# A change to a kernel

A Trainium2 kernel in raw Bass. Each change is traced through the code before it is run; then its result is given, and at the end why.

## The kernel

This version passes the check below. Parts that the changes do not touch are left out, as marked.

~~~python
import math
import concourse.bass as bass
from concourse import mybir
from contextlib import ExitStack
F32 = mybir.dt.float32
BF16 = mybir.dt.bfloat16
ALU = mybir.AluOpType
ACT = mybir.ActivationFunctionType
AX = mybir.AxisListType
B, T, D, HEADS = 4, 512, 512, 16
P = 128
C = D // P
NG = 4
DH = D // HEADS
TAPS = B
PAD = TAPS - 1
TP = T + PAD
TB = T // P
NI = C * B
EPS = 1e-6
NS = C * B
R_COND, R_GN, R_B3, R_BES, R_BEH, R_BN, R_GQ, R_GK, NR = 0, 4, 5, 6, 7, 8, 9, 10, 11
def build(nc, x, vec, w_emb, w_qk, w_v, w_out, w_rz, w_n, w_hh, b_rz, out):
    with ExitStack() as ctx:
        def sb(name, shape, dt=F32):
            return ctx.enter_context(nc.sbuf_tensor(name, shape, dt))
        def sem(name):
            return ctx.enter_context(nc.semaphore(name))
        ps = ctx.enter_context(nc.psum_tensor("ps", [P, 8 * 512], F32))
        bank = [ps[:, 512 * i:512 * i + 512] for i in range(8)]
        whh = sb("whh", [P, C, 3 * D])
        seq = sb("seq", [P, NI, TP])
        vecT = sb("vecT", [P, C, NR])
        ident = sb("ident", [P, P])
        arena = sb("arena", [P, 36608])
        def at(first, n):
            return arena[:, first:first + n]
        used = [0]
        def take(n):
            used[0] += n
            return at(used[0] - n, n)
        w_all = take(C * 3 * D)
        wqk = w_all[:, 0:8 * D].rearrange("p (c s k n) -> p c s k n", c=C, s=2, k=C)
        wv = w_all[:, 8 * D:12 * D].rearrange("p (k n) -> p k n", k=C)
        wout = take(C * D).rearrange("p (k n) -> p k n", k=C)
# ... lines 46 to 55 left out
        NPT = 3
# ... lines 57 to 59 left out
        oT = take(2 * C * T).rearrange("p (a c t) -> p a c t", a=2, c=C)
# ... lines 61 to 75 left out
        seq_cb = seq[:].rearrange("p (c b) t -> p c b t", c=C)
        s_apart = sem("s_apart")
        s_whh, s_wih, s_brz = sem("s_whh"), sem("s_wih"), sem("s_brz")
        PQ, PK, SS, OB = 4, 5, 6, 7
        l_vec, l_emb, l_v, l_out = sem("l_vec"), sem("l_emb"), sem("l_v"), sem("l_out")
        l_x = [sem(f"l_x{b}") for b in range(B)]
        l_qk = [sem(f"l_qk{c}") for c in range(C)]
        d_const, g_const = sem("d_const"), sem("g_const")
        p_emb, d_turn, d_mod, d_wout = sem("p_emb"), sem("d_turn"), sem("d_mod"), sem("d_wout")
        a_xsq, p_xs, a_rx, d_xn, g_xn = sem("a_xsq"), sem("p_xs"), sem("a_rx"), sem("d_xn"), sem("g_xn")
        p_proj, a_raw, a_sq = [[sem(f"{n}_{s}") for s in "qk"] for n in ("p_proj", "a_raw", "a_sq")]
        p_norm, a_ln, a_rn, d_n = [[sem(f"{n}_{s}") for s in "qk"] for n in ("p_norm", "a_ln", "a_rn", "d_n")]
        p_v, a_v, p_out, d_out = sem("p_v"), sem("a_v"), sem("p_out"), sem("d_out")
        p_s, d_max, d_top, p_top, a_top = sem("p_s"), sem("d_max"), sem("d_top"), sem("p_top"), sem("a_top")
# ... lines 90 to 95 stand in the diff
            return n >= 4 and n % 4 < 2
        def v_of(n, i):
            return n // 4 + 1, 2 * (n % 2) + i
        def out_of(n, i):
            return n // 4 - 1, 2 * (n % 2) + i
        def has_x(n):
            return n in (1, 5, 9)
        with nc.Block() as block:
            @block.sync
            def _(e):
                e.dma_start(vecT[:].rearrange("p c r -> p (c r)"), vec).then_inc(l_vec, 16)
                e.dma_start(seq_cb[:, :, 0, PAD:TP], x[:, :, 0, :]).then_inc(l_x[0], 16)
                for c in range(2):
                    e.dma_start(wqk[:, c].rearrange("p s k n -> p (s k n)"), w_qk[:, c, :]).then_inc(l_qk[c], 16)
                e.dma_start(wv.rearrange("p k n -> p (k n)"), w_v).then_inc(l_v, 16)
                for c in range(2, C):
                    e.dma_start(wqk[:, c].rearrange("p s k n -> p (s k n)"), w_qk[:, c, :]).then_inc(l_qk[c], 16)
                e.dma_start(seq_cb[:, :, 1, PAD:TP], x[:, :, 1, :]).then_inc(l_x[1], 16)
                e.dma_start(wout.rearrange("p k n -> p (k n)"), w_out).then_inc(l_out, 16)
# ... lines 115 to 127 stand in the diff
                    e.wait_ge(sem_, n)
                    e.sem_inc(s_apart, 1)
                def add_shift(b):
                    for c in range(C):
                        wait(d_xn, C * b + c + 1)
                        e.tensor_scalar(xnT[:, c], xnT[:, c], modT[:, 1, c, b:b + 1], 0.0, ALU.add, ALU.add
                                        ).then_inc(g_xn, 1)
                def add_first(n):
                    wait(a_exp, 8 * n + 4)
                    if n:
                        wait(p_sum, n)
                    e.tensor_tensor(acc, pT[:, (4 * n) % NPT], pT[:, (4 * n + 1) % NPT], ALU.add).then_inc(g_acc, 1)
                def add_third(n):
                    wait(g_acc, 2 * n + 1)
                    wait(a_exp, 8 * n + 6)
                    e.tensor_tensor(acc, acc, pT[:, (4 * n + 2) % NPT], ALU.add).then_inc(g_acc, 1)
                e.memset(ident[:], 0.0).then_inc(g_const, 1)
                wait(g_const, 1)
                e.affine_select(out=ident[:], in_=ident[:], compare_op=ALU.not_equal, fill=1.0, base=0,
                                pattern=[[-1, P]], channel_multiplier=1).then_inc(g_const, 1)
                e.memset(seq[:, :, 0:PAD], 0.0).then_inc(g_const, 1)
                add_shift(0)
                for n in range(NS):
                    add_first(n)
                    if has_x(n):
                        add_shift(n // 4 + 1)
                    add_third(n)
            @block.scalar
            def _(e):
                def squares_x(b):
# ... lines 158 to 160 left out
                    for c in range(C):
                        e.activation(xsq[:, c], seq_cb[:, c, b, PAD:TP], ACT.Square).then_inc(a_xsq, 1)
                def rms_x(b):
# ... lines 164 to 166 left out
                    e.activation(rxb, bank[SS], ACT.Ln, bias=eps[:], scale=1.0 / D).then_inc(a_rx, 1)
                    e.wait_ge(a_rx, 2 * b + 1)
                    e.activation(rxb, rxb, ACT.Exp, scale=-0.5).then_inc(a_rx, 1)
                def keep(s, n):
                    e.wait_ge(p_proj[s], n + 1)
                    if n:
                        e.wait_ge(d_n[s], n)
                    e.activation(raw[:, s], bank[PQ + s], ACT.Copy).then_inc(a_raw[s], 1)
                    if n:
                        e.wait_ge(p_norm[s], n)
                    e.activation(sqb[:, s], bank[PQ + s], ACT.Square).then_inc(a_sq[s], 1)
                def rms(s, n):
                    e.wait_ge(p_norm[s], n + 1)
                    e.activation(rnb[:, s], bank[SS], ACT.Ln, bias=eps[:], scale=1.0 / DH).then_inc(a_ln[s], 1)
# ... lines 181 to 191 left out
                def exponentials(n, j):
                    i = 4 * n + j
                    if i >= NPT:
                        e.wait_ge(p_pv, i - NPT + 1)
# ... lines 196 to 200 left out
                    for h in range(2):
                        e.wait_ge(p_st, 2 * i + h + 1)
                        e.activation(pT[:, i % NPT, 2 * h:2 * h + 2].rearrange("p g t -> p (g t)"),
                                     ps[:, 1024 * h:1024 * h + 1024], ACT.Exp).then_inc(a_exp, 1)
                def invert(n):
                    e.wait_ge(p_sum, n + 1)
                    if n:
                        e.wait_ge(d_o, n)
                    e.activation(rsum, bank[SS], ACT.Ln).then_inc(a_lsum, 1)
# ... lines 210 to 228 left out
                for n in range(NS):
# ... lines 230 to 237 left out
                    if n + 2 < NS:
# ... lines 239 to 242 left out
                    if n + 2 < NS:
                        keep(1, n + 2)
                        rms(0, n + 2)
                    exponentials(n, 2)
                    if n + 2 < NS:
                        rms(1, n + 2)
                    if has_v(n):
# ... lines 250 to 255 stand in the diff
                    e.wait_ge(a_rx, 2 * b + 2)
                    if b:
                        for s in range(2):
                            e.wait_ge(p_proj[s], C * b)
                        e.wait_ge(p_v, TB * b)
                    for c in range(C):
                        e.scalar_tensor_tensor(xnT[:, c], seq_cb[:, c, b, PAD:TP], modT[:, 0, c, b:b + 1], rxb,
                                               ALU.mult, ALU.mult).then_inc(d_xn, 1)
                def norm(s, n):
                    g = (gqs[:], vecT[:, 0, R_GK:R_GK + 1])[s]
# ... lines 266 to 268 left out
                    e.scalar_tensor_tensor((qT, kT)[s][:, n % 3], raw[:, s], g, rnb[:, s], ALU.mult, ALU.mult
                                           ).then_inc(d_n[s], 1)
# ... lines 271 to 286 left out
                def heads_out(n):
                    b, c = divmod(n, C)
                    e.wait_ge(a_rsum, n + 1)
                    if b >= 2:
                        e.wait_ge(p_out, C * (b - 1))
                    e.tensor_tensor(oT[:, b % 2, c], bank[OB], rsum, ALU.mult).then_inc(d_o, 1)
                def add_out(n, i):
                    b, c = out_of(n, i)
# ... lines 295 to 300 stand in the diff
                e.memset(ones_h[:], 1.0).then_inc(k, 1)
                e.memset(bank[PQ][:, 0:256], 0.0).then_inc(k, 1)
                e.memset(onesb[:], 0.0).then_inc(k, 1)
                e.memset(top_h[:], 0.0).then_inc(k, 1)
                e.wait_ge(k, 6)
                for g in range(NG):
                    q = slice(32 * g, 32 * g + 32)
# ... lines 308 to 311 left out
                e.tensor_scalar(gqs[:], vecT[:, 0, R_GQ:R_GQ + 1], float(DH) ** -0.5, None, ALU.mult).then_inc(k, 1)
                e.wait_ge(p_emb, 1)
                e.transpose(sT[:], bank[PQ][:, 0:256].rearrange("p (q c i) -> p q c i", q=2, c=C)).then_inc(d_turn, 1)
# ... lines 315 to 319 left out
                e.scalar_tensor_tensor(modT[:, 0], modT[:, 0], 1.0, vecT[:, :, R_GN:R_GN + 1].broadcast_to([P, C, B]),
                                       ALU.add, ALU.mult).then_inc(d_mod, 1)
# ... lines 322 to 333 left out
                for c in range(C):
                    d = wout[:, c, P * c:P * c + P]
                    e.tensor_tensor(d, d, ident[:], ALU.add).then_inc(d_wout, 1)
                for s in range(2):
                    for c in range(C):
                        e.tensor_copy(tap[:, :, B * c:B * c + B, s], vecT[:, c, 0:TAPS].rearrange("p (k a) -> p k a", a=1)
                                      .broadcast_to([P, TAPS, B]))
                        e.tensor_copy(b3x[:, B * c:B * c + B, s], vecT[:, c, R_B3:R_B3 + 1].broadcast_to([P, B]))
                for n in range(NS):
                    if n + 1 < NS:
                        maxima(n + 1, 0)
                    if has_out(n - 1):
                        add_out(n - 1, 1)
                    if n:
# ... lines 348 to 358 stand in the diff
                    if n + 2 < NS:
# ... lines 360 to 369 stand in the diff
                    for g in range(NG):
                        rows = slice(32 * g, 32 * g + 32)
                        last = e.matmul(dst[rows], w[:, rows], v, start=start, stop=stop)
                    return last
                def sums_x(b):
# ... lines 375 to 378 left out
                    for k in range(C):
                        e.wait_ge(a_xsq, C * b + k + 1)
                        product(bank[SS], ones[:], xsq[:, k], k == 0, k == C - 1).then_inc(p_xs, 1)
                def project(s, n, chunks):
                    b, c = divmod(n, C)
                    for k in chunks:
# ... lines 385 to 390 left out
                        last = product(bank[PQ + s], wqk[:, c, s, k], xnT[:, k], k == 0, k == C - 1)
                        if k == C - 1:
                            last.then_inc(p_proj[s], 1)
                def free(e, m, i, n):
                    if m >= -2 and has_v(m):
                        b, t = v_of(m, i)
                        e.wait_ge(a_v, TB * b + t + 1)
                    elif has_out(m):
                        b, c = out_of(m, i)
                        e.wait_ge(d_out, C * b + c + 1)
                    elif n >= 1:
                        e.wait_ge(a_sq[i], n)
                def norm(s, n):
# ... lines 404 to 416 left out
                    product(bank[SS], onesb[:], sqb[:, s], True, True).then_inc(p_norm[s], 1)
                def value_tile(n, i, chunks):
                    b, t = v_of(n, i)
                    for k in chunks:
# ... lines 421 to 424 left out
                        last = product(bank[PQ + i], xnT[:, k, P * t:P * t + P], wv[:, k], k == 0, k == C - 1)
                        if k == C - 1:
                            last.then_inc(p_v, 1)
                def out_tile(n, i, chunks):
                    b, c = out_of(n, i)
                    for k in chunks:
                        if k == 0:
                            if b == 0 and c == 0:
                                e.wait_ge(d_wout, C)
                            if c == 0:
                                e.wait_ge(d_o, C * b + C)
                            if n + 2 < NS:
                                e.wait_ge(a_sq[i], n + 3)
                            else:
                                free(e, 13 if n == NS else n - 1, i, 0)
                        last = product(bank[PQ + i], wout[:, k, P * c:P * c + P], oT[:, b % 2, k], k == 0, k == C - 1)
                        if k == C - 1:
                            last.then_inc(p_out, 1)
                def tile_x(n, i, chunks):
                    if has_v(n):
                        value_tile(n, i, chunks)
                    elif has_out(n):
                        out_tile(n, i, chunks)
                def scores(n, j):
                    if j == 0:
                        for s in range(2):
                            e.wait_ge(d_n[s], n + 1)
                    if n > 1 or (n and j):
                        e.wait_ge(a_exp, 8 * (n - 1) + 2 * j)
                    elif n or j:
                        e.wait_ge(d_max, 8 * n + 2 * j)
                    for g in range(NG):
# ... lines 457 to 462 stand in the diff
                    else:
                        e.wait_ge(a_lsum, n - 1)
                    e.wait_ge(d_top, n + 1)
                    for t in range(TB):
                        last = product(bank[SS][:, P * t:P * t + P], top_h[:, t], ident_h[:], True, True)
                    last.then_inc(p_top, 1)
                def shifted(n, j):
                    if j == 0:
                        e.wait_ge(a_top, n + 1)
                    if n + 1 == NS:
                        e.wait_ge(a_exp, 8 * n + 2 * j)
                    for g in range(NG):
                        if g % 2 == 0 and n + 1 < NS:
                            e.wait_ge(d_max, 8 * (n + 1) + 2 * j + g // 2 + 1)
                        q = slice(32 * g, 32 * g + 32)
                        e.matmul(bank[g], kT[q, n % 3, P * j:P * j + P], qT[q, n % 3], start=True, stop=False)
                    for g in range(NG):
                        q = slice(32 * g, 32 * g + 32)
                        last = e.matmul(bank[g], ones_h[q, :], mT[q, :], start=False, stop=True)
                        if g % 2:
                            last.then_inc(p_st, 1)
                def weigh(n, j):
                    b, c = divmod(n, C)
                    i = 4 * n + j
                    if j == 0:
                        e.wait_ge(a_v, TB * b + TB)
                        if n:
                            e.wait_ge(d_o, n)
                    e.wait_ge(a_exp, 2 * i + 2)
                    for g in range(NG):
                        h = slice(P * c + 32 * g, P * c + 32 * g + 32)
                        last = e.matmul(bank[OB][32 * g:32 * g + 32], v_nat[:, b % 2, j, h], pT[:, i % NPT, g],
                                        start=j == 0, stop=j == TB - 1)
                    last.then_inc(p_pv, 1)
                def sums(n):
                    e.wait_ge(a_top, min(n + 2, NS))
                    e.wait_ge(g_acc, 2 * n + 2)
                    for last_block in range(2):
                        src = pT[:, (4 * n + 3) % NPT] if last_block else acc
                        for g in range(NG):
                            last = e.matmul(bank[SS][32 * g:32 * g + 32], ones[:, 0:32], src[:, g], start=not last_block,
                                            stop=bool(last_block))
                    last.then_inc(p_sum, 1)
# ... lines 506 to 508 left out
                for k in range(C):
                    for G in range(NG):
                        last = e.matmul(bank[PQ][32 * G:32 * G + B, 0:256], vecT[:, k, 0:B], wemb[:, k, :, G, :],
                                        start=k == 0, stop=k == C - 1)
                last.then_inc(p_emb, 1)
# ... lines 514 to 523 left out
                scores(0, 0)
                project(1, 1, range(C))
                scores(0, 1)
                norm(0, 1)
                value_tile(-1, 0, range(C))
                scores(0, 2)
                norm(1, 1)
# ... lines 531 to 537 stand in the diff
                    if n:
                        weigh(n - 1, 3)
                        sums(n - 1)
                    shifted(n, 0)
                    if ahead:
                        project(0, n + 2, range(0, 3))
                    if more:
                        scores(n + 1, 1)
                    if ahead:
                        project(0, n + 2, range(3, 4))
                    weigh(n, 0)
# ... lines 549 to 561 left out
                    shifted(n, 2)
# ... lines 563 to 565 left out
                    if more:
                        scores(n + 1, 3)
                    tile_x(n, 0, range(3, 4))
                    weigh(n, 2)
                    tile_x(n, 1, range(0, 1))
                    shifted(n, 3)
# ... lines 572 to 659 stand in the diff
                return v
            if len(shape) == 3:
                return v.rearrange("p (a b) -> p a b", a=shape[1])
            return v.rearrange("p (a b c) -> p a b c", a=shape[1], b=shape[2])
        NH = NI // 2
# ... lines 665 to 670 left out
        z_d0 = tile([P, 2, HS])
        zero = tile([P, P])
        prd = tile([P, 2, TAPS * NI * 2])
        blk = tile([P, 2, P])
# ... lines 675 to 681 stand in the diff
        N_CLEAR = 9
        TILE_BLOCKS = B * 2 * NG + C * B
        def h_of(u, h):
            return hb[:, u, h, 0:HS].rearrange("p (i s) -> p i s", s=3)[:, :, 2]
        POOL_OPS = 9
        s_store = sem("out_store")
        stores = [(P * i, P) for i in range(TB - 1)] + [(T - P, 64), (T - 64, 32), (T - 32, 32)]
# ... lines 689 to 700 stand in the diff
                def bring_moving(q, k):
                    tile_, i = q // TILE_BLOCKS + 1, q % TILE_BLOCKS
                    if i < B * 2 * NG:
                        j = i % (2 * NG)
                        src = wrz[:, k, P * j:P * j + P]
                    else:
                        src = seq[:, B * k + i % B, PAD + P * tile_:PAD + P * tile_ + P]
                    e.dma_start(moving[:, k, :], src).then_inc(s_moving[k], 16)
# ... lines 709 to 716 stand in the diff
                    bring_moving(0, k)
                first = 2 * HALF
                for tile_ in range(TB - 1):
                    for i in range(TILE_BLOCKS):
                        q = tile_ * TILE_BLOCKS + i
                        for k in range(C):
                            if q + 1 < (TB - 1) * TILE_BLOCKS:
                                e.wait_ge(st["s_part"], C * q + k + 1)
                                bring_moving(q + 1, k)
                        if i < B * 2 * NG:
                            b, j = divmod(i, 2 * NG)
                            e.wait_ge(st["s_taken"], q + 2)
                            e.dma_start(gi_d[b, P * (tile_ + 1):P * (tile_ + 2), j, :], blk[:, j % 2]).then_inc(s_kept[j % 2], 16)
# ... lines 730 to 744 left out
                e.wait_ge(st["s_seed_z"], 2 * T)
                e.sem_inc(s_ring[0], 16 * NG)
# ... lines 747 to 750 left out
            def _(e):
                def step(t, u):
                    half = (e.snap(2 * t + 1), e.snap(2 * t + 2))
                    h4 = e.snap(2 * t + 4)
                    now = e.snap(t + PAD)
                    def turn_rn(h):
                        e.wait_ge(st["s_rn"], half[h])
# ... lines 758 to 760 left out
                    def turn_z(h):
                        e.wait_ge(st["s_z"], half[h])
# ... lines 763 to 765 left out
                    def scan_n(h):
                        e.wait_ge(st["s_sig"], half[h])
                        e.tensor_tensor_scan(pre[:, h], r_d0[:, h], trn[:, h, 1, 0:2 * NH], 0.0,
                                             ALU.mult, ALU.add).then_inc(st["s_pre"], 1)
                    def scan_h(h):
                        e.wait_ge(st["s_tanh"], half[h])
# ... lines 772 to 783 left out
                    e.tensor_tensor(x_now, x_now,
                                    hb[:, 1 - u, :, 0:HS].rearrange("p h (b c s) -> p h c b s", c=2, s=3)[:, :, :, :, 2],
                                    ALU.add).then_inc(st["s_x3"], 1)
# ... lines 787 to 791 left out
                def take_n(c, b, first, count):
                    e.wait_ge(st["s_part"], e.snap(count * C))
                    e.tensor_scalar(gate_of(c)[:, bass.ds(b, 1), first:first + P],
                                    bank[FB][:, 0:P].rearrange("p (a t) -> p a t", a=1), vecT[:, c, R_BN:R_BN + 1], None,
                                    ALU.add).then_inc(st["s_taken"], 1)
# ... lines 797 to 803 left out
                for h in range(2):
                    e.tensor_copy(h_of(0, h).rearrange("p (b c) -> p b c", b=B),
                                  vecT[:, 2 * h:2 * h + 2, 0:B].rearrange("p c b -> p b c")).then_inc(c, 1)
# ... lines 807 to 809 left out
                for tile_ in range(TB):
                    first = P * tile_
                    if tile_ + 1 < TB:
                        done = TILE_BLOCKS * tile_
# ... lines 814 to 821 left out
                        for c in range(C):
                            with e.Fori(0, B) as b:
                                for v in range(2):
                                    step(b * 2 + (first + 64 + 8 * c + v), v)
                                take_n(c, b, first + P, e.snap(b + (done + 2 * NG * B + B * c + 1)))
                        first += 96
                    with e.Fori(0, (P * (tile_ + 1) - first) // 2) as it:
                        for v in range(2):
                            step(it * 2 + (first + v), v)
            @block.scalar
            def _(e):
                e.wait_ge(st["s_clear"], N_CLEAR)
                e.preload_act_table_set("sigmoid_and_others")
                n_in = trn[:, :, 1, 0:2 * NH].rearrange("p h (i s) -> p h i s", s=2)[:, :, :, 1]
                def bring(t):
# ... lines 837 to 843 stand in the diff
                e.wait_ge(st["s_open"], 1)
                e.wait_ge(s_ring[0], 16 * NG)
                for h in range(2):
                    seed_rn(h, 0)
# ... lines 848 to 850 left out
                with e.Fori(0, T // RING) as it:
                    for v in range(RING):
                        u = v % 2
                        t = it * RING + v
                        s = (v + 1) % RING
                        half = (e.snap(2 * t + 1), e.snap(2 * t + 2))
# ... lines 857 to 867 left out
                        def new(h):
                            e.wait_ge(st["s_pre"], half[h])
# ... lines 870 to 872 left out
                        if s % HALF == 0:
                            e.wait_ge(s_ring[s // HALF], (it + (1 if s else 2)) * (16 * NG))
# ... lines 875 to 886 left out
            def _(e):
                wv = whh[:].rearrange("p c (q G n) -> p c q G n", q=3, G=NG)
                def step(t, u):
                    half = (e.snap(2 * t + 1), e.snap(2 * t + 2))
                    def products(dst, gates, h, k2):
                        n = len(range(3)[gates]) * 64
                        for k in (2 * k2, 2 * k2 + 1):
                            hv = h_of(u, k // 2).rearrange("p (b c) -> p b c", c=2)[:, :, k % 2]
                            for G in range(NG):
                                last = e.matmul(bank[dst[h]][32 * G:32 * G + B, 0:n], hv,
# ... lines 897 to 914 left out
                def part(stationary, chunks, q):
                    if 0 in chunks:
                        e.wait_ge(st["s_taken"], e.snap(q + 1))
                    for k in chunks:
                        e.wait_ge(s_moving[k], e.snap(q * 16 + 16))
                        for g in range(NG):
                            last = e.matmul(bank[FB][32 * g:32 * g + 32, 0:P], stationary(k, g), moving[:, k, :],
# ... lines 922 to 924 left out
                for b in RN + RZ:
                    for G in range(NG):
                        last = e.matmul(bank[b][32 * G:32 * G + B, 0:P], zero[:, 0:B], zero, start=True, stop=True)
                last.then_inc(st["s_open"], 1)
                for tile_ in range(TB):
                    first = P * tile_
                    if tile_ + 1 < TB:
                        done, rows = TILE_BLOCKS * tile_, PAD + P * (tile_ + 1)
# ... lines 933 to 949 left out
            def _(e):
                e.wait_ge(st["s_clear"], N_CLEAR)
                s = st["s_pool"]
                def wait(sem_, n):
                    e.wait_ge(sem_, n)
                    e.sem_inc(s_apart, 1)
                with e.Fori(0, T // 2) as it:
                    t = e.snap(it * 2)
                    t3 = e.snap(it * 2 + PAD)
                    wait(st["s_x3"], it * 2 + 2)
                    def conv(src, n):
                        for k in range(TAPS):
                            w = 2 * NI
                            last = e.tensor_tensor(prd[:, 0, w * k:w * k + w].rearrange("p (i s) -> p i s", s=2),
                                                   tap[:, k], src[:, :, bass.ds(t + k, 2)], ALU.mult)
                        last.then_inc(s, 1)
                        wait(s, it * POOL_OPS + n)
                        e.tensor_tensor(prd[:, 1, 0:64], prd[:, 0, 0:64], prd[:, 0, 64:128], ALU.add).then_inc(s, 1)
                        wait(s, it * POOL_OPS + n + 1)
                        e.tensor_tensor(prd[:, 1, 64:96], prd[:, 1, 0:32], prd[:, 1, 32:64], ALU.add).then_inc(s, 1)
                        wait(s, it * POOL_OPS + n + 2)
                    part = prd[:, 1, 64:96].rearrange("p (i s) -> p i s", s=2)
                    conv(seq, 1)
                    e.tensor_tensor(seq2[:, :, bass.ds(t3, 2)], seq[:, :, bass.ds(t3, 2)], part, ALU.add).then_inc(s, 1)
                    wait(s, it * POOL_OPS + 4)
                    conv(seq2, 5)
                    e.tensor_tensor(prd[:, 1, 96:128].rearrange("p (i s) -> p i s", s=2), part, b3x[:], ALU.add).then_inc(s, 1)
                    wait(s, it * POOL_OPS + 8)
                    e.tensor_tensor(seq[:, :, bass.ds(t, 2)], seq2[:, :, bass.ds(t3, 2)],
                                    prd[:, 1, 96:128].rearrange("p (i s) -> p i s", s=2), ALU.add).then_inc(s, 1)
                    wait(s, it * POOL_OPS + 9)
_INS = ['x', 'cond_2048', 'L0_cond_W_emb', 'L0_cond_b_emb', 'L0_cond_g_norm', 'L0_cond_W_qkv', 'L0_cond_g_q',
        'L0_cond_g_k', 'L0_cond_W_out', 'L1_cond_W_ih', 'L1_cond_W_hh', 'L1_cond_b_ih', 'L1_cond_b_hh', 'L3_cond_b']
def kernel(**inputs):
# ... lines 984 to 987 left out
    def rows(w):
# ... lines 989 to 995 left out
    def by_head(g):
        return np.broadcast_to(np.tile(g, NG)[:, None], (P, C))
# ... lines 998 to 1024 left out
~~~

## The check

Each version is built for the chip and then run in the instruction-level simulator with its race detector on. The run must end, and the outputs must be finite and agree with the reference within bounds. A version can fail by a data race, a semaphore race, a deadlock, NaN or inf, wrong values, a read of memory that it has not written, or a refusal by the build. The simulator fills memory that was never written with NaN and refuses most reads of bytes that still belong to an earlier tile.

## Change 1, to the kernel above

~~~diff
--- before.py
+++ after.py
@@ -90,6 +90,32 @@
         d_hi = sem("d_hi")
         p_st, a_exp, p_pv, g_acc = sem("p_st"), sem("a_exp"), sem("p_pv"), sem("g_acc")
         p_sum, a_lsum, a_rsum, d_o = sem("p_sum"), sem("a_lsum"), sem("a_rsum"), sem("d_o")
+        wrz = at(0, 8 * D).rearrange("p (k n) -> p k n", k=C)
+        wn = at(8 * D, 4 * D).rearrange("p (k n) -> p k n", k=C)
+        n_early = at(8192, C * 3 * P).rearrange("p (c b t) -> p c b t", c=C, b=3)
+        gi_n = at(9728, NI * (T + 1)).rearrange("p (i t) -> p i t", i=NI)
+        bias_rz = at(18432, 2 * D)
+        bias_hh = at(19456, 2 * D)
+        stg = (at(20992, 2 * D), at(22016, 2 * D), at(20992, 2 * D), at(6144, 2 * D))
+        SLOT, RING, HALF = 384, 16, 8
+        ring = at(19456, RING * SLOT).rearrange("p (s n) -> p s n", s=RING)
+        gi_d = nc.dram_tensor("gi_d", (B, T, 2 * NG, P), F32).ap()
+        s_wn, g_bias, g_sum, g_clear, s_bhn = sem("s_wn"), sem("g_bias"), sem("g_sum"), sem("g_clear"), sem("s_bhn")
+        g_unit, g_take, g_last, g_n = sem("g_unit"), sem("g_take"), sem("g_last"), sem("g_n")
+        g_store = [sem(f"g_store{b}") for b in range(B)]
+        s_ring = [sem("s_ring0"), sem("s_ring1")]
+        UNIT = (("n", 0), ("n", 1), (0, 0), (0, 1), ("n", 2), (1, 0), (1, 1), ("n", 3), (2, 0), (2, 1))
+        FINAL = (PQ, PK, 0, 1)
+        def broadcast(v):
+            return v.rearrange("(a n) -> a n", a=1).broadcast_to([P, v.shape[0]])
+        def gate_of(c):
+            return gi_n.rearrange("p (h b c) t -> p h c b t", h=2, c=2)[:, c // 2, c % 2]
+        def load_ring(e, half, first):
+            slots = slice(HALF * half, HALF * half + HALF)
+            for g in range(NG):
+                e.dma_start(ring[32 * g:32 * g + B, slots, 0:2 * P],
+                            gi_d[:, first:first + HALF, 2 * g:2 * g + 2, :].rearrange("b t q n -> b t (q n)")
+                            ).then_inc(s_ring[half], 16)
         def has_v(n):
             return n < 0 or (n % 4 >= 2 and n // 4 + 1 < B)
         def has_out(n):
@@ -115,13 +141,32 @@
                 for b in range(2, B):
                     e.dma_start(seq_cb[:, :, b, PAD:TP], x[:, :, b, :]).then_inc(l_x[b], 16)
                 e.dma_start(whh[:].rearrange("p k n -> p (k n)"), w_hh).then_inc(s_whh, 16)
+                e.wait_ge(p_v, TB * B)
+                e.dma_start(w_all[:, 8 * D:12 * D], w_n).then_inc(s_wn, 16)
                 for s in range(2):
                     e.wait_ge(p_proj[s], NS)
-                e.wait_ge(p_v, TB * B)
                 e.dma_start(w_all[:, 0:8 * D], w_rz).then_inc(s_wih, 16)
-                e.dma_start(w_all[:, 8 * D:12 * D], w_n).then_inc(s_wih, 16)
+                for s in range(2):
+                    e.wait_ge(d_n[s], NS)
+                e.dma_start(bias_rz, broadcast(b_rz[0:2 * D])).then_inc(g_bias, 16)
+                e.dma_start(bias_hh, broadcast(b_rz[2 * D:4 * D])).then_inc(g_bias, 16)
+                for b in range(B):
+                    if b + 1 < B:
+                        e.wait_ge(g_take, UNIT.index((b, 1)) + 1)
+                    else:
+                        e.wait_ge(g_clear, 1)
+                        for g in range(NG):
+                            v = b_rz[4 * D + P * g:4 * D + P * g + P]
+                            e.dma_start(ring[32 * g:32 * g + B, :, 2 * P:SLOT],
+                                        v.rearrange("(a s n) -> a s n", a=1, s=1).broadcast_to([B, RING, P])).then_inc(s_bhn, 16)
+                        e.wait_ge(g_take, len(UNIT) + 2)
+                    e.dma_start(gi_d[b, 0:P].rearrange("t j n -> t (j n)"), stg[b]).then_inc(g_store[b], 16)
+                for b in range(B):
+                    e.wait_ge(g_store[b], 16)
+                for half in range(2):
+                    load_ring(e, half, HALF * half)
+                e.wait_ge(s_bhn, NG * 16)
                 e.wait_ge(s_whh, 16)
-                e.wait_ge(s_wih, 32)
             @block.gpsimd
             def _(e):
                 def wait(sem_, n):
@@ -250,6 +295,15 @@
                         values(n, 0)
                     exponentials(n, 3)
                 invert(NS - 1)
+                e.preload_act_table_set("sigmoid_and_others")
+                e.wait_ge(p_pv, 4 * NS)
+                e.wait_ge(g_take, UNIT.index(("n", C - 1)) + 1)
+                for c in range(C):
+                    e.activation(gate_of(c)[:, 0:3, 0:P], n_early[:, c], ACT.Identity, bias=vecT[:, c, R_BN:R_BN + 1])
+                for c in range(C):
+                    e.wait_ge(g_n, c + 1)
+                    e.activation(gate_of(c)[:, 3, 0:P], bank[SS][:, P * c:P * c + P], ACT.Identity,
+                                 bias=vecT[:, c, R_BN:R_BN + 1])
             @block.vector
             def _(e):
                 def scale_x(b):
@@ -295,6 +349,21 @@
                     e.wait_ge(p_out, C * b + c + 1)
                     e.tensor_tensor(seq_cb[:, c, b, PAD:TP], seq_cb[:, c, b, PAD:TP], bank[PQ + i], ALU.add
                                     ).then_inc(d_out, 1)
+                def take(u):
+                    e.wait_ge(g_unit, u + 1)
+                    b, q = UNIT[u]
+                    if b == "n":
+                        e.tensor_copy(n_early[:, q].rearrange("p b t -> p (b t)"), bank[PQ + u % 2][:, 0:3 * P]
+                                      ).then_inc(g_take, 1)
+                    else:
+                        if b == 2 and q == 0:
+                            e.wait_ge(g_store[0], 16)
+                        part = slice(D * q, D * q + D)
+                        e.tensor_tensor(stg[b][:, part], bank[PQ + u % 2], bias_rz[:, part], ALU.add).then_inc(g_take, 1)
+                def sum_biases():
+                    e.wait_ge(g_bias, 32)
+                    e.tensor_tensor(bias_rz, bias_rz, bias_hh, ALU.add).then_inc(g_sum, 1)
+                    e.wait_ge(g_sum, 1)
                 k = d_const
                 e.memset(eps[:], EPS).then_inc(k, 1)
                 e.memset(ones[:], 1.0).then_inc(k, 1)
@@ -348,11 +417,17 @@
                         heads_out(n - 1)
                     if n + 1 < NS:
                         maxima(n + 1, 1)
+                        if n + 2 == NS:
+                            take(0)
                         maxima(n + 1, 2)
                     if n + 2 < NS:
                         norm(0, n + 2)
                     if has_x(n):
                         scale_x(n // 4 + 1)
+                    if n + 2 == NS:
+                        take(1)
+                        sum_biases()
+                        take(2)
                     if n + 1 < NS:
                         maxima(n + 1, 3)
                         split(n + 1)
@@ -360,10 +435,23 @@
                         norm(1, n + 2)
                     if has_out(n):
                         add_out(n, 0)
+                for u in range(3, len(UNIT)):
+                    take(u)
                 heads_out(NS - 1)
-                for n in (NS, NS + 1):
-                    for i in range(2):
-                        add_out(n, i)
+                for b in range(B - 1):
+                    e.wait_ge(g_store[b], 16)
+                e.wait_ge(d_o, NS)
+                e.memset(ring.rearrange("p s n -> p (s n)"), 0.0).then_inc(g_clear, 1)
+                for c in range(C):
+                    e.wait_ge(p_out, C * (B - 1) + c + 1)
+                    e.tensor_tensor(seq_cb[:, c, B - 1, PAD:TP], seq_cb[:, c, B - 1, PAD:TP], bank[FINAL[c]], ALU.add
+                                    ).then_inc(d_out, 1)
+                for q in range(2):
+                    part = slice(D * q, D * q + D)
+                    e.wait_ge(g_last, q + 1)
+                    e.tensor_tensor(stg[B - 1][:, part], bank[2 + q], bias_rz[:, part], ALU.add).then_inc(g_take, 1)
+                e.wait_ge(p_pv, 4 * NS)
+                e.memset(gi_n[:, :, T], 0.0)
             @block.tensor
             def _(e):
                 def product(dst, w, v, start, stop):
@@ -457,6 +545,50 @@
                         q = slice(32 * g, 32 * g + 32)
                         last = e.matmul(bank[g], qT[q, n % 3, P * j:P * j + P], kT[q, n % 3], start=True, stop=True)
                     last.then_inc(p_s, 1)
+                def gates(first, last):
+                    rows = slice(PAD, PAD + P)
+                    for p in range(first, last):
+                        u, k = divmod(p, C)
+                        b, q = UNIT[u]
+                        if u == 0 and k == 0:
+                            e.wait_ge(s_wn, 16)
+                            e.wait_ge(d_out, C * (B - 1))
+                        if u == 2 and k == 0:
+                            e.wait_ge(s_wih, 16)
+                        if u >= 2 and k == 0:
+                            e.wait_ge(g_take, u - 1)
+                        if b == "n":
+                            done = product(bank[PQ + u % 2][:, 0:3 * P], wn[:, k, P * q:P * q + P], seq[:, B * k:B * k + 3, rows],
+                                           k == 0, k == C - 1)
+                        else:
+                            done = product(bank[PQ + u % 2], seq[:, B * k + b, rows], wrz[:, k, D * q:D * q + D],
+                                           k == 0, k == C - 1)
+                        if k == C - 1:
+                            done.then_inc(g_unit, 1)
+                def out_last(c, chunks):
+                    for k in chunks:
+                        if k == 0 and c < 2:
+                            e.wait_ge(g_take, len(UNIT) - 1 + c)
+                        if k == 0 and c >= 2:
+                            e.wait_ge(a_exp, 8 * NS)
+                        if k == C - 1:
+                            e.wait_ge(d_o, NS)
+                        done = product(bank[FINAL[c]], wout[:, k, P * c:P * c + P], oT[:, (B - 1) % 2, k], k == 0, k == C - 1)
+                    if C - 1 in chunks:
+                        done.then_inc(p_out, 1)
+                def gates_last():
+                    rows = slice(PAD, PAD + P)
+                    for q in range(2):
+                        for k in range(C):
+                            if q == 0:
+                                e.wait_ge(d_out, C * (B - 1) + k + 1)
+                            done = product(bank[2 + q], seq[:, B * k + B - 1, rows], wrz[:, k, D * q:D * q + D], k == 0, k == C - 1)
+                        done.then_inc(g_last, 1)
+                    for c in range(C):
+                        for k in range(C):
+                            done = product(bank[SS][:, P * c:P * c + P], wn[:, k, P * c:P * c + P], seq[:, B * k + B - 1, rows],
+                                           k == 0, k == C - 1)
+                        done.then_inc(g_n, 1)
                 def turn_tops(n):
                     if n + 1 < NS:
                         e.wait_ge(a_ln[1], n + 2)
@@ -531,7 +663,7 @@
                 value_tile(-1, 1, range(C))
                 scores(0, 3)
                 turn_tops(0)
-                for n in range(NS):
+                for n in range(NS - 2):
                     more, ahead = n + 1 < NS, n + 2 < NS
                     if more:
                         scores(n + 1, 0)
@@ -572,88 +704,39 @@
                     tile_x(n, 1, range(1, 4))
                     if more:
                         turn_tops(n + 1)
-                weigh(NS - 1, 3)
-                sums(NS - 1)
-                for n in (NS, NS + 1):
-                    for i in range(2):
-                        out_tile(n, i, range(C))
-        SLOT, RING, HALF = 384, 16, 8
-        wrz = at(0, 8 * D).rearrange("p (k n) -> p k n", k=C)
-        wn = at(8 * D, 4 * D).rearrange("p (k n) -> p k n", k=C)
-        gi_n = at(6144, NI * (T + 1)).rearrange("p (i t) -> p i t", i=NI)
-        stg = at(14352, 2 * 2 * D).rearrange("p (s n) -> p s n", s=2)
-        bias_rz = at(17424, 2 * D)
-        ring = at(18448, RING * SLOT).rearrange("p (s n) -> p s n", s=RING)
-        seq2 = at(24592, NI * TP).rearrange("p (i t) -> p i t", i=NI)
-        bias_hh = at(24592, 2 * D)
-        gi_d = nc.dram_tensor("gi_d", (B, T, 2 * NG, P), F32).ap()
-        g_bias, g_sum, g_clear = sem("g_bias"), sem("g_sum"), sem("g_clear")
-        g_rz, g_n = sem("g_rz"), sem("g_n")
-        g_add, g_act = sem("g_add"), sem("g_act")
-        g_store = [sem("g_store0"), sem("g_store1")]
-        s_bhn = sem("s_bhn")
-        NB = 3
-        def broadcast(v):
-            return v.rearrange("(a n) -> a n", a=1).broadcast_to([P, v.shape[0]])
-        def gate_of(c):
-            return gi_n.rearrange("p (h b c) t -> p h c b t", h=2, c=2)[:, c // 2, c % 2]
-        with nc.Block() as block:
-            @block.sync
-            def _(e):
-                e.dma_start(bias_rz, broadcast(b_rz[0:2 * D])).then_inc(g_bias, 16)
-                e.dma_start(bias_hh, broadcast(b_rz[2 * D:4 * D])).then_inc(g_bias, 16)
-                e.wait_ge(g_clear, 1)
-                for g in range(NG):
-                    v = b_rz[4 * D + P * g:4 * D + P * g + P]
-                    e.dma_start(ring[32 * g:32 * g + B, :, 2 * P:SLOT],
-                                v.rearrange("(a s n) -> a s n", a=1, s=1).broadcast_to([B, RING, P])).then_inc(s_bhn, 16)
-                for b in range(B):
-                    e.wait_ge(g_add, 2 * b + 2)
-                    e.dma_start(gi_d[b, 0:P].rearrange("t j n -> t (j n)"), stg[:, b % 2]).then_inc(g_store[b % 2], 16)
-                e.wait_ge(s_bhn, NG * 16)
-                for i in range(2):
-                    e.wait_ge(g_store[i], 32)
-            @block.tensor
-            def _(e):
-                rows = slice(PAD, PAD + P)
-                for b in range(B):
-                    for q in range(2):
-                        u = 2 * b + q
-                        if u >= NB:
-                            e.wait_ge(g_add, u - NB + 1)
-                        for k in range(C):
-                            last = e.matmul(bank[u % NB], seq[:, B * k + b, rows], wrz[:, k, D * q:D * q + D],
-                                            start=k == 0, stop=k == C - 1)
-                        last.then_inc(g_rz, 1)
+                n = NS - 2
+                for j in range(4):
+                    scores(n + 1, j)
+                    if j == 0:
+                        weigh(n - 1, 3)
+                        sums(n - 1)
+                    else:
+                        weigh(n, j - 1)
+                        gates(5 * j - 2, 5 * j)
+                    shifted(n, j)
+                    gates(5 * j, 5 * j + 3)
+                turn_tops(n + 1)
+                n = NS - 1
+                for j in range(4):
+                    if j == 0:
+                        weigh(n - 1, 3)
+                        sums(n - 1)
+                    else:
+                        gates(16 + 5 * j, 19 + 5 * j)
+                        weigh(n, j - 1)
+                    shifted(n, j)
+                    if j < 3:
+                        gates(19 + 5 * j - (j == 0), 21 + 5 * j)
+                gates(34, C * len(UNIT))
+                weigh(n, 3)
+                sums(n)
+                for c in (2, 3, 0, 1):
+                    out_last(c, range(C - 1))
                 for c in range(C):
-                    if c >= 2:
-                        e.wait_ge(g_act, c - 1)
-                    for k in range(C):
-                        last = e.matmul(bank[NB + c % 2], wn[:, k, P * c:P * c + P], seq[:, B * k:B * k + B, rows],
-                                        start=k == 0, stop=k == C - 1)
-                    last.then_inc(g_n, 1)
-            @block.vector
-            def _(e):
-                e.memset(ring.rearrange("p s n -> p (s n)"), 0.0).then_inc(g_clear, 1)
-                e.memset(gi_n[:, :, T], 0.0)
-                e.wait_ge(g_bias, 32)
-                e.tensor_tensor(bias_rz, bias_rz, bias_hh, ALU.add).then_inc(g_sum, 1)
-                e.wait_ge(g_sum, 1)
-                for b in range(B):
-                    if b >= 2:
-                        e.wait_ge(g_store[b % 2], 16 * (b // 2))
-                    for q in range(2):
-                        u = 2 * b + q
-                        part = slice(D * q, D * q + D)
-                        e.wait_ge(g_rz, u + 1)
-                        e.tensor_tensor(stg[:, b % 2, part], bank[u % NB], bias_rz[:, part], ALU.add).then_inc(g_add, 1)
-            @block.scalar
-            def _(e):
-                for c in range(C):
-                    e.wait_ge(g_n, c + 1)
-                    e.activation(gate_of(c)[:, :, 0:P], bank[NB + c % 2].rearrange("p (b t) -> p b t", b=B), ACT.Identity,
-                                 bias=vecT[:, c, R_BN:R_BN + 1]).then_inc(g_act, 1)
-        used[0] = 32832
+                    out_last(c, range(C - 1, C))
+                gates_last()
+        seq2 = at(25600, NI * TP).rearrange("p (i t) -> p i t", i=NI)
+        used[0] = 33840
         def tile(shape):
             v = take(math.prod(shape[1:]))
             if len(shape) == 2:
@@ -675,7 +758,6 @@
         moving = tile([P, C, P])
         st = {n: sem(n) for n in ("s_clear", "s_open", "s_h", "s_rn", "s_z", "s_tr", "s_sig", "s_pre",
                                   "s_tanh", "s_seed_rn", "s_seed_z", "s_x3", "s_pool", "s_part", "s_taken")}
-        s_ring = [sem("s_ring0"), sem("s_ring1")]
         s_kept = [sem("s_kept0"), sem("s_kept1")]
         s_moving = [sem(f"s_moving{k}") for k in range(C)]
         RN, RZ, FB = (0, 1), (2, 3), 4
@@ -689,12 +771,6 @@
         def store(e, first, n):
             e.wait_ge(st["s_pool"], POOL_OPS * ((first + n) // 2))
             e.dma_start(out[:, :, first:first + n], seq[:, :, first:first + n]).then_inc(s_store, 16)
-        def load_ring(e, half, first):
-            slots = slice(HALF * half, HALF * half + HALF)
-            for g in range(NG):
-                e.dma_start(ring[32 * g:32 * g + B, slots, 0:2 * P],
-                            gi_d[:, bass.ds(first, HALF), 2 * g:2 * g + 2, :].rearrange("b t q n -> b t (q n)")
-                            ).then_inc(s_ring[half], 16)
         with nc.Block() as block:
             @block.sync
             def _(e):
@@ -709,8 +785,6 @@
                 def next_half(first):
                     e.wait_ge(st["s_seed_z"], 2 * (first - HALF))
                     load_ring(e, first // HALF % 2, first)
-                for half in range(2):
-                    load_ring(e, half, HALF * half)
                 for i in range(2):
                     e.sem_inc(s_kept[i], 16)
                 for k in range(C):
@@ -837,7 +911,7 @@
                     e.activation(n_in, gi_n[:, :, bass.ds(t, 1)].rearrange("p (h i) a -> p h (i a)", h=2), ACT.Copy)
                 def seed_rn(h, s):
                     e.activation(bank[RN[h]][:, 0:P].rearrange("p (q n) -> p q n", q=2),
-                                 at(18448 + SLOT * s + 64 * h, 512).rearrange("p (q w) -> p q w", q=2)[:, :, 0:64], ACT.Copy).then_inc(st["s_seed_rn"], 1)
+                                 at(19456 + SLOT * s + 64 * h, 512).rearrange("p (q w) -> p q w", q=2)[:, :, 0:64], ACT.Copy).then_inc(st["s_seed_rn"], 1)
                 def seed_z(h, s):
                     e.activation(bank[RZ[h]][:, 0:64], ring[:, s, P + 64 * h:P + 64 * h + 64], ACT.Copy
                                  ).then_inc(st["s_seed_z"], 1)
~~~

### Trace

1. The hunks in order.
   - Setup: `wrz`, `wn`, `n_early` (8192..9728), `gi_n` (9728..17936), `bias_rz` (18432), `bias_hh` (19456), `stg` (20992, 22016, 20992, 6144) and `ring` (19456..25600), with semaphores `s_wn`, `g_unit`, `g_take`, `g_last`, `g_n` and four `g_store`. `load_ring` now uses a plain slice.
   - Sync: weights for the gates load early. Biases, stores and first ring loads move into block 1.
   - Scalar: `gate_of` is filled from `n_early` and from `bank[SS]`.
   - Vector: `take`, `sum_biases`, ring clear, adds from `FINAL`, two last gate adds.
   - Tensor: `gates`, `out_last`, `gates_last`, and rewritten loops for tiles 14 and 15.
   - The middle block goes. `seq2` moves to 25600, `used` to 33840. The literal in `seed_rn` becomes 19456.

2. Do the gate pieces cover 0..40 once? Tile 14 runs 0-3, 3-5, 5-8, 8-10, 10-13, 13-15, 15-18. Tile 15 runs 18-21, 21-24, 24-26, 26-29, 29-31, 31-34, then 34-40. There is no gap and no repeat. Every unit ends at k = 3 and raises `g_unit`, giving 10.

3. Is PQ/PK free for unit 0? The last users are the output tiles of n = 13, batch 2. Unit 0 waits `d_out >= 12`, which those adds reach. Units u >= 2 wait `g_take >= u - 1`, meaning that unit u-2, in the same bank, was read. `seq` of batches 0..2 is final at 12 too.

4. Can tile 14 deadlock? DVE runs maxima(15,0), add_out(13,1), heads_out(13), maxima(15,1), take(0), maxima(15,2), take(1), sum, take(2), maxima(15,3), split(15).
   - take(0) needs p = 3, behind scores(15,1) and weigh(14,0). That needs `d_o >= 14`, already given by heads_out(13).
   - shifted(14,2) needs maxima(15,2), which follows take(0) only.
   - take(2) needs p = 11, after shifted(14,2). p = 12 waits `g_take >= 2`, and p = 16 waits 3.
   - shifted(14,3) needs maxima(15,3), after take(2). `turn_tops(15)` needs split(15).
   - `sum_biases` needs `g_bias` 32, behind `d_n` = 16, whose norms ran at n = 13.

   No cycle appears in the printed lines.

5. Tile 15: p = 20 waits `g_take >= 4`, so take(3), which follows heads_out(14). That needs sums(14), earlier on PE. Where `invert(14)` sits on Scalar is left out; an exponentials(15,0) before it is fed by shifted(15,0), also before p = 20. take(8) waits `g_store[0]`, whose DMA waits `g_take >= 4`. Nothing circular.

6. Staging reuse. `stg[2]` is `stg[0]`, guarded by `g_store[0]`. The ring clear overwrites `bias_hh` and `stg[0..2]`: it follows the sum on the same engine with `g_sum` waited, and three store waits. The sync loads into the ring follow `g_clear`. `stg[3]` lies over `wout`; its writes wait `g_last`, raised by matmuls issued after every `out_last`, and matmuls complete in program order.

7. `out_last`: banks 4 and 5 wait `g_take` 9 and 10, covering units 8 and 9. Banks 0 and 1 wait `a_exp >= 128`, all exponentials. Chunks 0..2 of `oT` came from heads 12..14, covered by weigh(15,0)'s `d_o >= 15`; chunk 3 waits `d_o >= 16`. The four open groups are in four banks, so no `start` clears another's bits. `p_out` rises 13, 14, 15, 16 in c order, as DVE waits.

8. `gates_last`, first half: banks 2 and 3 were last read by exponentials, so `a_exp` covers them. Each has its own `g_last`, so DVE reading bank 2 while PE writes bank 3 touches different banks. Batch 3's `seq` chunks wait `d_out` 13..16.

9. `gates_last`, second half. Is SS free at the start? `d_o >= 16` implies `a_rsum` 16, so `invert(15)` has read it. Then, for each c, four chunks are written to `bank[SS][:, P * c:P * c + P]`, and `done.then_inc(g_n, 1)` fires once per c. Scalar runs `e.wait_ge(g_n, c + 1)` and reads `bank[SS][:, P * c:P * c + P]`.
   - c = 0: columns 0..127 finish and `g_n` = 1. PE goes straight on to c = 1, columns 128..255 of bank 6, with no wait.
   - Scalar, released by `g_n` = 1, reads columns 0..127 of bank 6, all 128 partitions.
   - The same happens with c = 1 against c = 2, and c = 2 against c = 3. Only the last read is alone.

   Could a line stop it? In that loop PE waits on nothing. Could Scalar be late enough? Its earlier waits, `p_pv` 64 and `g_take` 8, and four `n_early` activations give no order against PE. The removed block alternated two banks and held PE by `g_act`; that wait is gone.

10. Do disjoint columns help? The PSUM page of the Trainium skill states that a TensorE write and a ScalarE read in one bank and quadrant collide even at disjoint columns, without arbitration, and asks for guards per bank. Each `product` covers all four quadrants. So bank 6 is accessed by two unordered engines. The values would be intact if only bytes counted: `start` clears bits, not data, and c = 0 is complete.

11. Remaining places.
    - `gi_n` writes wait `p_pv` 64 and follow `invert(15)`. Whether `oT` or another attention buffer lies under `gi_n`, `n_early`, the staging buffers or `ring` depends on left-out `take` lines.
    - `load_ring` with `first:first + HALF` suits integers. `next_half` uses `first // HALF % 2` as a list index, which points to integers; the calls after the tile loop are left out.
    - `seq2` is 25600 + 8240 = 33840, matching `used[0]`, and leaves 2768 floats for tiles. Some shapes are left out, so that sum cannot be formed.
    - `s_ring` gets 64 per half from block 1, replacing the removed loads. The scalar wait of 64 is met, and later loads wait `s_seed_z`.
    - The early `w_n` load waits `p_v` 16 and `w_rz` waits both `p_proj`, so the replaced weights are dead.

12. Weighing: schedule, counts and staging hold where printed. The one open access is `bank[SS]` in `gates_last`, written by TensorE for c + 1 while ScalarE reads c, with no semaphore back. It recurs three times, and no printed line orders it. The layout doubts rest on unseen lines. The forecast is a race reported as a PSUM bank conflict; a pass would require a detector that compares only bytes.

Verdict before the run: it fails with a data race (chance of passing: 27 in 100).

### Result

The version failed with a data race.

~~~text
PsumBankConflict: PSUM bank conflict (core 0): Activation READ(ps) and the earlier PE WRITE(ps) both use PSUM bank 6, partitions 0-31, and nothing orders them: the earlier instruction is PE instruction #2861 and engine Activation is only synchronized with PE instructions through #2848.
Prior Instruction I-5183 :  PE Matmult out=[dt.float32@ps_set+3200:[[4096, 32], [1, 128]]] in=[dt.float32@seq_set+7728:[[8240, 128], [1, 128]], dt.float32@arena_set+5760:[[36608, 128], [1, 32]]] start_tensor_calc=False stop_tensor_calc=True tile_size=(128, 32) tile_position=(0, 0) 
Current Instruction I-1183 : ACT Activation wait:S[g_n]>=1 out=[dt.float32@arena_set+12806:[[36608, 128], [1, 128]]] in=[dt.float32@ps_set+3072:[[4096, 128], [1, 128]], dt.float32@vecT_set+8:[[44, 128], [1, 1]], 1, 0] func=ActivationFunctionType.Identity 
~~~

## Trying a fix

Step 9 found it. `ps_set+3200` is the c = 1, k = 3, g = 0 matmul of `gates_last`; `ps_set+3072` is the c = 0 read, released by `g_n` at PE #2848. ScalarE must wait until all C groups of bank 6 are finished.

~~~diff
--- before.py
+++ after.py
@@ -302,5 +302,5 @@
                     e.activation(gate_of(c)[:, 0:3, 0:P], n_early[:, c], ACT.Identity, bias=vecT[:, c, R_BN:R_BN + 1])
                 for c in range(C):
-                    e.wait_ge(g_n, c + 1)
+                    e.wait_ge(g_n, C)
                     e.activation(gate_of(c)[:, 3, 0:P], bank[SS][:, P * c:P * c + P], ACT.Identity,
                                  bias=vecT[:, c, R_BN:R_BN + 1])
~~~

`g_n` reaches C only with the last matmul into bank 6, so all four reads follow every write there. TensorE waits on nothing from these reads, so no cycle arises, and the semaphore total stays C. `g_last` serves separate banks, as does each `p_out` of batch 3. The remaining risk is the second block, which the stopped run may not have reached: the moved `seq2`, the early ring loads and overlaps set by left-out `take` lines. Chance of passing: 83 in 100.

The patched version passed the check.

The pass confirms that no access to bank 6 is left unordered and that nothing later fails in the simulator; the patched version was not run on a chip. The patch cures the fault and gives up only the overlap of ScalarE's early slice reads with later matmuls. "ScalarE must wait until all C groups of bank 6 are finished" is too strong: alternating two banks, with a wait back on TensorE as in the removed block, would also serve.

## Why change 1 failed

The deciding rule is the bank rule of the PSUM page of the Trainium skill: two engines on one bank and quadrant collide whatever columns they touch. A count per slice orders the bytes of that slice, not the bank.

Before the change, the lines were protected by alternating `bank[NB + c % 2]` and by TensorE's wait on `g_act` before it reused a bank.

On a chip, by that page, overlap raises `PSUM_COLLISION` and readers mostly get wrong data. Whether the timing meets there was not run.

The trace in hindsight. The forecast before the first run was right, and for the right cause. Steps 9 and 10 decided it, and both hold. The pass of the patched version, with only the `g_n` wait altered, settles the doubts of step 11 for the simulator: buffers under `gi_n` and `ring`, the integer slice in `load_ring`, and the tile space. It also bears out the deadlock tracing of steps 4 and 5. Those step 11 doubts rested on left-out lines, as did the place of `invert(14)` in step 5.

To carry over. When a change packs several matmul results into column slices of one PSUM bank and signals each slice separately, check that no engine reads an early slice while TensorE still writes a later one. The guard must cover the bank and quadrant, not the columns.
